# A change to a kernel

A Trainium2 kernel in raw Bass. Each change is traced through the code before it is run; then its result is given, and at the end why.

## The inputs

From the reference program:

~~~python
kernel_name = 'mk_cond_seq_d2_seqx_r4_13ce27'
~~~

The reference program's inputs, by name, type and shape:

~~~text
x: float32 [16, 256, 256]
cond_1024: float32 [16, 256]
mask_BxSxSx11_ik0: int32 [16, 256, 256, 11]
L0_cond_W_self: float32 [256, 512]
L0_cond_b_self: float32 [256]
L0_cond_w_bias: float32 [11]
L0_cond_b_bias: float32 []
L0_cond_Wq: float32 [2, 256, 256]
L0_cond_bq: float32 [2, 256]
L0_cond_Wk: float32 [2, 256, 256]
L0_cond_bk: float32 [2, 256]
L0_cond_Wout: float32 [2, 16, 16, 256]
L0_cond_bout: float32 [2, 256]
L1_cond_mat_qkv_w: float32 [768, 256]
L1_cond_q_bias: float32 [256]
L1_cond_v_bias: float32 [256]
L1_cond_scale_mul: float32 [1, 16, 1, 1]
L1_cond_proj_w: float32 [256, 256]
L1_cond_proj_b: float32 [256]
L1_cond_ada_w: float32 [1536, 256]
L1_cond_ada_b: float32 [1536]
L1_cond_fc1_w: float32 [1024, 256]
L1_cond_fc1_b: float32 [1024]
L1_cond_fc2_w: float32 [256, 1024]
L1_cond_fc2_b: float32 [256]
~~~

## The kernel

This version passes the check below. Parts that the changes do not touch are left out, as marked.

~~~python
from contextlib import ExitStack
import concourse.bass as bass
from concourse import mybir
from concourse.alu_op_type import AluOpType as ALU
F32 = mybir.dt.float32
BF16 = mybir.dt.bfloat16
I32 = mybir.dt.int32
ACT = mybir.ActivationFunctionType
AX_X = mybir.AxisListType.X
P = 128
B, N, F = 16, 256, 256
T = N // P
C2 = F // P
H, HD = 16, 16
HT = P // HD
M, L = 20, 11
G4 = 4 * M
DFF = 1024
NEG = -9000000000000000.0
LN_EPS = 1e-06
NORM_EPS2 = 1e-24
MAX_SCALE_MUL = 4.605170185988092
SEED = 1597463007.0
SLOT = 16
NSLOT = 6
KROWS = NSLOT * SLOT
Q_PARTS = (0, 0, 0, 1, 1, 2)
K_PARTS = (0, 1, 2, 0, 1, 0)
def ge(eng, sem, value):
    if not isinstance(value, int) or value > 0:
        eng.wait_ge(sem, value)
def turns(turn, eng, stages):
    def peeled(i):
        turn(*(i - back if 0 <= i - back < B else None for back in range(stages)), i % 2)
    for i in range(5):
        peeled(i)
    with eng.Fori(0, (B - 6) // 2) as i:
        turn(*(i * 2 + 5 - back for back in range(stages)), 1)
        turn(*(i * 2 + 6 - back for back in range(stages)), 0)
    for i in range(B - 1, B + stages - 1):
        peeled(i)
def loads(b, par):
    return (b - par) * 8 + 16
def following(f):
    return None if f is None or (isinstance(f, int) and f == B - 1) else f + 1
def build(nc, t):
    with ExitStack() as top:
        def alloc(scope, name, shape, dt=F32):
            return scope.enter_context(nc.sbuf_tensor(name, shape, dt))
        def sems(scope, *names):
            return [scope.enter_context(nc.semaphore(n)) for n in names]
        ps = top.enter_context(nc.psum_tensor("ps", [P, 8, 512], F32))
# ... lines 53 to 72 left out
        LATE = 9 * 16
        with ExitStack() as graph:
# ... lines 75 to 85 left out
            with ExitStack() as setup:
# ... lines 87 to 109 left out
                def _(sp):
                    sp.dma_start(condT[:], t["condT"].rearrange("(k p) b -> p k b", p=P)).then_inc(first_in, 16)
                    sp.dma_start(w_c[:], t["w_selfT"][F:2 * F, :].rearrange("(k p) n -> p k n", p=P)).then_inc(first_in, 16)
                    sp.dma_start(w_x[:], t["w_selfT"][0:F, :].rearrange("(k p) n -> p k n", p=P)).then_inc(first_in, 16)
                    for k in range(C2):
                        sp.dma_start(x20[:, k, :].rearrange("p (b m) -> p b m", m=M),
                                     t["xT"][k * P:(k + 1) * P, :].rearrange("p (b n) -> p b n", b=B)[:, :, 0:M]
                                     ).then_inc(first_in, 16)
                    sp.dma_start(w_k[:], t["w_kT"].rearrange("d (k p) n -> p d k n", p=P)).then_inc(kv_in, 16)
                    sp.dma_start(w_o[:], t["w_oT"].rearrange("d (k p) n -> p d k n", p=P)).then_inc(kv_in, 16)
                    sp.dma_start(w_ada[:], t["w_adaT"].rearrange("(k p) n -> p k n", p=P)).then_inc(ada_in, 16)
                    sp.dma_start(w_q[:], t["w_qT"].rearrange("d (k p) n -> p d k n", p=P)).then_inc(kv_in, 16)
                    sp.wait_ge(kv_in, 48)
                    sp.wait_ge(small_in, 9 * 16)
                @block.gpsimd
                def _(pool):
                    nc.gpsimd.memset(ident[:], 0.0).then_inc(chain, 1)
                    nc.gpsimd.memset(head_of_row[:], 1.0).then_inc(chain, 1)
                    nc.gpsimd.memset(ones[:], 1.0).then_inc(consts_set, 1)
                    nc.gpsimd.memset(neg_half[:], -0.5).then_inc(consts_set, 1)
                    nc.gpsimd.memset(ln_eps[:], LN_EPS).then_inc(consts_set, 1)
                    nc.gpsimd.memset(zero[:], 0.0).then_inc(consts_set, 1)
                    pool.wait_ge(chain, 2)
                    nc.gpsimd.affine_select(out=ident[:], in_=ident[:], compare_op=ALU.not_equal, fill=1.0, base=0,
                                            pattern=[[-1, P]], channel_multiplier=1).then_inc(consts_set, 1)
                    nc.gpsimd.affine_select(out=head_of_row[:], in_=head_of_row[:], compare_op=ALU.is_ge, fill=0.0,
                                            base=0, pattern=[[-HD, HT]], channel_multiplier=1).then_inc(chain, 1)
                    pool.wait_ge(chain, 3)
                    nc.gpsimd.affine_select(out=head_of_row[:], in_=head_of_row[:], compare_op=ALU.is_ge, fill=0.0,
                                            base=HD - 1, pattern=[[HD, HT]], channel_multiplier=-1).then_inc(consts_set, 1)
                    pool.wait_ge(consts_set, 5)
                    nc.gpsimd.tensor_copy(ident_b[:], ident[:]).then_inc(consts_set, 1)
                @block.scalar
                def _(act):
# ... lines 144 to 161 left out
                    for c in range(2 * C2):
# ... lines 163 to 165 left out
                        act.wait_ge(kv_mm, 2 * c + 2)
                        nc.scalar.activation(v_all[:, c, :], ps[:, 5, 0:B * M], ACT.Copy).then_inc(kv_out, 1)
                @block.vector
                def _(dve):
# ... lines 170 to 197 left out
                    for j in range(6 * C2):
                        scaled = 2 * C2 <= j < 4 * C2
                        nc.vector.tensor_scalar(ada[:, j, :], ps[:, 6, j * B:(j + 1) * B], b_ada[:, j:j + 1],
                                                1.0 if scaled else 0.0, ALU.add, ALU.add).then_inc(ada_out, 1)
                @block.tensor
                def _(pe):
# ... lines 204 to 242 left out
        with ExitStack() as ffn:
            ffn_block(nc, ffn, t, alloc, sems, ps, dict(
                x_res=x_res, ident=ident, neg_half=neg_half, ln_eps=ln_eps, zero=zero, w_fc1=w_fc1, w_fc2=w_fc2, ada=ada, b_fc1=b_fc1, b_fc2=b_fc2))
def halves(ps, bank):
    return ps[:, bank, :].rearrange("p (a n) -> p a n", a=2)
def graph_block(nc, scope, t, alloc, sems, ps, g):
# ... lines 249 to 281 left out
    def feat_at(b):
        return x_res[:, bass.ds(b * T, T), :]
    @block.sync
    def _(sp):
        def turn(f, b, c, par):
            if f is not None:
                ge(sp, feat_mm, f - 1)
                sp.dma_start(xT[:, par], t["xT"][:, bass.ds(f * N, N)].rearrange("(k p) n -> p k n", p=P)).then_inc(xT_in[par], 16)
                ge(sp, lab_w, f - 1)
                ge(sp, cnt_made, f - 1)
                sp.dma_start(adj[:, par].rearrange("p (t e) -> p t e", t=T),
                             t["adj"][bass.ds(f * N, N), :].rearrange("(t p) e -> p t e", p=P)).then_inc(adj_in[par], 16)
            if b is not None:
                ge(sp, x_made, b - 1)
                sp.dma_start(x_in[:, 1 - par], t["x"][bass.ds(b * N, N), :].rearrange("(t p) f -> p t f", p=P)
                             ).then_inc(x_arrived[1 - par], 16)
        turns(turn, sp, 3)
    @block.gpsimd
    def _(pool):
        own = head_of_row[:].unsqueeze(2).broadcast_to([P, HT, M])
        def shift(b, par, d):
            pool.wait_ge(max_made, 2 * b + d + 1)
            nc.gpsimd.tensor_tensor(scores[:, par, d], scores[:, par, d], row_max[:, d].unsqueeze(3).broadcast_to([P, T, H, M]),
                                    ALU.subtract).then_inc(shifted, 1)
        def normalise(b, par, d):
            pool.wait_ge(rec_made, 2 * b + d + 1)
            nc.gpsimd.tensor_tensor(scores[:, par, d], scores[:, par, d], inverse[:, d].unsqueeze(3).broadcast_to([P, T, H, M]),
                                    ALU.mult).then_inc(norm_made, 1)
        def turn(f, b, c, par):
            if b is not None:
                ge(pool, vt_mm, 2 * b)
                for k in range(2 * C2):
                    nc.gpsimd.tensor_tensor(v_masked[:, k], v_all[:, k, bass.ds(b * M, M)].unsqueeze(1).broadcast_to([P, HT, M]),
                                            own, ALU.mult).then_inc(vm_made, 1)
                shift(b, 1 - par, 0)
            if f is not None:
                ge(pool, aff_mm, 2 * (f - 1))
                for k in range(2 * C2):
                    nc.gpsimd.tensor_tensor(k_blocks[:, par, k], k_all[:, k, bass.ds(f * M, M)].unsqueeze(1).broadcast_to([P, HT, M]),
                                            own, ALU.mult).then_inc(kb_made, 1)
            if b is not None:
                shift(b, 1 - par, 1)
                normalise(b, 1 - par, 0)
                normalise(b, 1 - par, 1)
        turns(turn, pool, 3)
    @block.scalar
    def _(act):
        def exponentials(b, par, d):
            act.wait_ge(shifted, 2 * b + d + 1)
            nc.scalar.activation(scores[:, par, d], scores[:, par, d], ACT.Exp).then_inc(exp_made, 1)
        def take_queries(f, par, d):
            act.wait_ge(q_mm, 2 * f + d + 1)
            for k in range(C2):
                nc.scalar.activation(qT[:, par, d, k, :], halves(ps, 2 + d)[:, k, :], ACT.Identity,
                                     bias=b_q[:, d, k:k + 1], scale=float(HD) ** -0.5).then_inc(q_out, 1)
        def take_weights(c, d):
            act.wait_ge(wT_mm, 2 * c + d + 1)
            ge(act, pv_mm, c)
            nc.scalar.activation(weightT[:, d], ps[0:G4, 6:8, :].rearrange("p t (c n) -> p t c n", c=4),
                                 ACT.Copy).then_inc(wT_out, 1)
        def turn(f, b, c, par):
            if f is not None:
                act.wait_ge(nz_made, f + 1)
                ge(act, feat_out, f)
                for k in range(C2):
                    nc.scalar.activation(cond[:, k, :], nz[:], ACT.Identity, bias=b_self[:, k:k + 1],
                                         scale=q_cond[:, k, bass.ds(f, 1)]).then_inc(cond_made, 1)
            if c is not None:
                take_weights(c, 0)
                take_weights(c, 1)
            if f is not None:
                take_queries(f, par, 0)
            if b is not None:
                exponentials(b, 1 - par, 0)
                act.wait_ge(vt_mm, 2 * b + 2)
                ge(act, pv_mm, b - 1)
                nc.scalar.activation(v_blocks[:, 1 - par], ps[0:G4, 0, :].rearrange("p (c v) -> p c v", v=64),
                                     ACT.Copy).then_inc(vb_made, 1)
                exponentials(b, 1 - par, 1)
            if f is not None:
                ge(act, aff_mm, 2 * (f - 1))
                take_queries(f, par, 1)
        turns(turn, act, 3)
    @block.vector
    def _(dve):
# ... lines 367 to 376 left out
        def nonzero(f):
            dve.wait_ge(sums_mm, f + 1)
            ge(dve, cond_made, C2 * f)
            nc.vector.tensor_scalar(nz[:], halves(ps, 4)[:, 0, :], 0.0, None, ALU.not_equal).then_inc(nz_made, 1)
        def features(f):
            dve.wait_ge(feat_mm, f + 1)
            dve.wait_ge(cond_made, C2 * (f + 1))
            nc.vector.tensor_tensor(feat_at(f), halves(ps, 1), cond[:], ALU.add).then_inc(feat_out, 1)
        def label_products(f, par):
            dve.wait_ge(adj_in[par], loads(f, par))
# ... lines 387 to 406 left out
        def take_output(c):
            dve.wait_ge(pv_mm, c + 1)
            ge(dve, out_mm, c)
            for k in range(C2):
                nc.vector.scalar_tensor_tensor(out=outT[:, k, :], in0=halves(ps, 1)[:, k, :], scalar=b_out_sum[:, k:k + 1],
                                               in1=feat_at(c)[:, k, :], op0=ALU.add, op1=ALU.add).then_inc(outT_made, 1)
        def residual(c, par):
            dve.wait_ge(out_mm, c + 1)
            dve.wait_ge(x_arrived[par], loads(c, par))
            dve.wait_ge(outT_made, C2 * (c + 1))
            nc.vector.scalar_tensor_tensor(
                out=x_res[:, bass.ds(c * T, T), :].rearrange("p t f -> p (t f)"), in0=ps[:, 0, :], scalar=0.0,
                in1=x_in[:, par].rearrange("p t f -> p (t f)"), op0=ALU.max, op1=ALU.add).then_inc(x_made, 1)
        def turn(f, b, c, par):
            if f is not None:
                nonzero(f)
                features(f)
            if b is not None:
                raw_scores(b, 1 - par, 0)
            if f is not None:
                label_products(f, par)
            if b is not None:
                raw_scores(b, 1 - par, 1)
            if c is not None:
                take_output(c)
            if b is not None:
                sums(b, 1 - par, 0)
            if f is not None:
                label_sums(f, par)
            if b is not None:
                sums(b, 1 - par, 1)
            if f is not None:
                edge_biases(f, par)
            if c is not None:
                residual(c, par)
        turns(turn, dve, 3)
    @block.tensor
    def _(pe):
        def raw_scores(b, par, d):
# ... lines 446 to 448 left out
            if d == 0:
                pe.wait_ge(nz_made, B if following(b) is None else b + 2)
                pe.wait_ge(vm_made, 2 * C2 * (b + 1))
                ge(pe, x_made, b - 1)
# ... lines 453 to 495 left out
        def output_channels(c, par, fronts):
            pe.wait_ge(wT_out, 2 * c + 2)
            pe.wait_ge(feat_out, fronts)
            pe.wait_ge(vb_made, c + 1)
            for m in range(C2):
                for d in range(2):
                    for j in range(2):
                        mm = nc.tensor.matmul(halves(ps, 1)[64 * j:64 * j + 64, m, :], v_blocks[:, par, 2 * (C2 * d + m) + j, :],
                                              weightT[:, d, :, 2 * m + j, :], start=(d == 0), stop=(d == 1))
            mm.then_inc(pv_mm, 1)
        def output_tokens(c, backs):
            pe.wait_ge(outT_made, C2 * (c + 1))
            pe.wait_ge(vb_made, backs)
            for tt in range(T):
                for k in range(C2):
                    mm = nc.tensor.transpose(ps[:, 0, (C2 * tt + k) * P:(C2 * tt + k + 1) * P], outT[:, k, tt * P:(tt + 1) * P],
                                             ident[:])
            mm.then_inc(out_mm, 1)
        def turn(f, b, c, par):
            if f is not None:
                row_sums(f, par)
                features(f, par)
            if c is not None:
                weights_of(c, par, 0)
            if b is not None:
                raw_scores(b, 1 - par, 0)
                values_transposed(b, 0)
            if c is not None:
                weights_of(c, par, 1)
            if f is not None:
                queries(f, 0)
            if b is not None:
                raw_scores(b, 1 - par, 1)
                values_transposed(b, 1)
            if c is not None:
                output_channels(c, par, B if f is None else f + 1)
            if f is not None:
                queries(f, 1)
            if c is not None:
                output_tokens(c, B if b is None else b + 1)
        turns(turn, pe, 3)
def norm_stats(nc, x_res, b, stats, stats_made):
    for tt in range(T):
        nc.vector.bn_stats(stats[:, tt, :], x_res[:, bass.ds(b * T + tt, 1), :].rearrange("p a f -> p (a f)")).then_inc(stats_made, 1)
def norm_moments(nc, stats, mean_var, mv_made):
    for tt in range(T):
        nc.vector.bn_aggr(mean_var[:, tt, :], stats[:, tt, :]).then_inc(mv_made, 1)
def norm_root(pool, nc, b, mean_var, g, var_eps, rstd, mv_made, eps_made, rstd_made):
    pool.wait_ge(mv_made, T * (b + 1))
    nc.gpsimd.tensor_tensor(var_eps[:], mean_var[:, :, 1], g["ln_eps"][:], ALU.add).then_inc(eps_made, 1)
    pool.wait_ge(eps_made, b + 1)
    nc.gpsimd.tensor_tensor(rstd[:], var_eps[:], g["neg_half"][:], ALU.pow).then_inc(rstd_made, 1)
def attention_block(nc, scope, t, alloc, sems, ps, g):
# ... lines 549 to 551 left out
    HH = T * 2 * H
    parts_dram = nc.dram_tensor("parts_dram", (2, HT, 3, HD, C2 * N), BF16, kind="Internal").ap()
    stats = alloc(scope, "stats", [P, T, 6])
    mean_var = alloc(scope, "mean_var", [P, T, 2])
# ... lines 556 to 567 left out
    parts = alloc(scope, "parts", [P, 2, 3, C2 * N], BF16)
    rest = alloc(scope, "rest", [P, 2, C2 * N])
    q_stack = alloc(scope, "q_stack", [KROWS + 1, 2, H, N], BF16)
    k_stack = alloc(scope, "k_stack", [KROWS + 1, 2, H, N], BF16)
# ... lines 572 to 580 left out
    b_gated = alloc(scope, "b_gated", [P, C2, B])
    (stats_made, mv_made, eps_made, rstd_made, xhat_made, xt_mm, x1_out, qk_mm, qk_out, v_mm, v_out, sq_made, ss_made,
     root_step, qkn_made, qkt_mm, high_made, rest_made, mid_made, low_made, parts_out, stack_in, s_mm, max_made, m_mm, m_out,
     m_low_in, m_high_in, st_mm, exp_made, pv_mm, os_out, otok_mm, den_made, otok_made, ot_mm, ot_out, proj_mm, proj_out,
     res_mm, res_made, consts, gated_bias) = sems(
        scope, "stats_made", "mv_made", "eps_made", "rstd_made", "xhat_made", "xt_mm", "x1_out", "qk_mm", "qk_out", "v_mm",
        "v_out", "sq_made", "ss_made", "root_step", "qkn_made", "qkt_mm", "high_made", "rest_made", "mid_made", "low_made",
        "parts_out", "stack_in", "s_mm", "max_made_a", "m_mm", "m_out", "m_low_in", "m_high_in", "st_mm", "exp_made_a",
        "pv_mm_a", "os_out", "otok_mm", "den_made", "otok_made", "ot_mm", "ot_out", "proj_mm", "proj_out", "res_mm",
        "res_made", "consts", "gated_bias")
    m_row_in = (m_low_in, m_high_in)
    block = scope.enter_context(nc.Block())
    SLOTS = 10
    ROW_GROUPS = 16
    FIRST = (0, 0, 1, 2, 4, 6, 8, 10, 12, 14, 16)
    def groups(s):
        return range(FIRST[s], FIRST[s + 1])
    def group_bank(n):
        return 3 + (n if n < 10 else n + 1) % 3
    def maxima_bank(i):
        return 3 + (10, 17)[i] % 3
    @block.sync
    def _(sp):
        def turn(f, b, c, d, par):
            if f is None:
                return
            ge(sp, stack_in, f * (9 * 16))
            for part, made in enumerate((high_made, mid_made, low_made)):
                for w in range(2):
                    sp.wait_ge(made, 2 * f + w + 1)
                    sp.dma_start(parts_dram[w, :, part], parts[:, w, part]).then_inc(parts_out, 16)
            sp.wait_ge(parts_out, 6 * 16 * (f + 1))
            ge(sp, st_mm, f * 8 - 8)
            def rows(stack, at, n):
                return stack[at * SLOT:(at + n) * SLOT, par].rearrange("p (h c) n -> p h (c n)", c=C2)
            def whole(w, part, n):
                return parts_dram[w, :, part:part + n].rearrange("h a d x -> (a d) h x")
            for slot, part in enumerate(Q_PARTS):
                sp.dma_start(rows(q_stack, slot, 1), whole(0, part, 1)).then_inc(stack_in, 16)
            for slot, n in ((0, 3), (3, 2), (5, 1)):
                sp.dma_start(rows(k_stack, slot, n), whole(1, 0, n)).then_inc(stack_in, 16)
        turns(turn, sp, 4)
    @block.gpsimd
    def _(pool):
        nc.gpsimd.memset(v_ones[:], 1.0).then_inc(consts, 1)
        pool.wait_ge(consts, 1)
        nc.gpsimd.memset(k_stack[KROWS:KROWS + 1], 1.0).then_inc(consts, 1)
        pool.wait_ge(consts, 2)
        norm_root(pool, nc, 0, mean_var, g, var_eps, rstd, mv_made, eps_made, rstd_made)
        def turn(f, b, c, d, par):
            ahead = following(f)
            if ahead is not None:
                norm_root(pool, nc, ahead, mean_var, g, var_eps, rstd, mv_made, eps_made, rstd_made)
            if f is not None:
                for w in range(2):
                    pool.wait_ge(mid_made, 2 * f + w + 1)
                    nc.gpsimd.tensor_tensor(parts[:, w, 2, :], rest[:, w, :], parts[:, w, 1, :], ALU.subtract).then_inc(low_made, 1)
        turns(turn, pool, 4)
    @block.scalar
    def _(act):
        def shift_scale(n, par):
            act.wait_ge(xt_mm, n + 1)
            ge(act, v_mm, n - 1)
            for k in range(C2):
                nc.scalar.activation(x1T[:, par, k, :], halves(ps, 1)[:, k, :], ACT.Identity,
                                     bias=ada[:, 4 * C2 + k, bass.ds(n, 1)],
                                     scale=ada[:, 2 * C2 + k, bass.ds(n, 1)]).then_inc(x1_out, 1)
        def square(f, tt):
            act.wait_ge(qk_out, T * f + tt + 1)
            ge(act, ss_made, f)
            nc.scalar.activation(squares[:, tt, :], qk[:, tt, :], ACT.Square).then_inc(sq_made, 1)
        def take_v(b, par):
            act.wait_ge(v_mm, b + 1)
            ge(act, pv_mm, 4 * (b - 1))
            if isinstance(b, int):
                ge(act, consts, 2)
            nc.scalar.activation(v_ones[:, par, :, :, 0:HD], halves(ps, 0).rearrange("p t (h d) -> p t h d", d=HD),
                                 ACT.Copy).then_inc(v_out, 1)
        def take_maxima(b, par, i):
            act.wait_ge(m_mm, 2 * b + i + 1)
            ge(act, m_row_in[i], 16 * b)
            nc.scalar.activation(neg_maxT[:, i, :], ps[0:HT, maxima_bank(i), 0:N // 2].bitcast(BF16), ACT.Copy).then_inc(m_out, 1)
            act.wait_ge(m_out, 2 * b + i + 1)
            act.dma_start(q_stack[KROWS:KROWS + 1, par, HT * i:HT * (i + 1)], neg_maxT[:, i, :]).then_inc(m_row_in[i], 16)
        def probabilities(c, s):
            act.wait_ge(st_mm, 8 * c + s + 1)
            ge(act, pv_mm, 4 * c + s // 2 - 1)
            nc.scalar.activation(probsT[:, s % 4, :], ps[:, 6:8, :].rearrange("p a n -> p (a n)"),
                                 ACT.Exp).then_inc(exp_made, 1)
        def take_sums(c, i):
            act.wait_ge(pv_mm, 4 * c + 2 * i + 2)
            ge(act, otok_mm, c)
            nc.scalar.activation(o_sumsT[:, i, :], ps[:, 2, :], ACT.Copy).then_inc(os_out, 1)
        def add_bias_v(d):
            act.wait_ge(ot_mm, d + 1)
            ge(act, proj_mm, d)
            for k in range(C2):
                nc.scalar.activation(oT[:, k, :], halves(ps, 0)[:, k, :], ACT.Identity, bias=b_v[:, k:k + 1]).then_inc(ot_out, 1)
        def gate(d):
            act.wait_ge(proj_mm, d + 1)
            ge(act, res_mm, d)
            if isinstance(d, int):
                ge(act, gated_bias, C2)
            for k in range(C2):
                nc.scalar.activation(projT[:, k, :], halves(ps, 1)[:, k, :], ACT.Identity, bias=b_gated[:, k, bass.ds(d, 1)],
                                     scale=ada[:, k, bass.ds(d, 1)]).then_inc(proj_out, 1)
        def turn(f, b, c, d, par):
            for s in range(SLOTS):
                if f is not None and s == 2:
                    square(f, 1)
                if c is not None and s < 8:
                    probabilities(c, s)
                if f is not None and s == 1:
                    square(f, 0)
                if b is not None and s == 2:
                    take_v(b, 1 - par)
                if f is not None and s == 4:
                    ge(act, parts_out, 6 * 16 * f)
                    for w in range(2):
                        act.wait_ge(qkt_mm, 2 * f + w + 1)
                        nc.scalar.activation(parts[:, w, 0, :], ps[:, w, :], ACT.Copy).then_inc(high_made, 1)
                if f is not None and s == 5:
                    for w in range(2):
                        act.wait_ge(rest_made, 2 * f + w + 1)
                        nc.scalar.activation(parts[:, w, 1, :], rest[:, w, :], ACT.Copy).then_inc(mid_made, 1)
                if b is not None and s == 7:
                    take_maxima(b, 1 - par, 0)
                if d is not None and s == 7:
                    add_bias_v(d)
                if c is not None and s == 6:
                    take_sums(c, 0)
                if d is not None and s == 8:
                    gate(d)
            if following(f) is not None:
                shift_scale(following(f), 1 - par)
            if c is not None:
                take_sums(c, 1)
            if b is not None:
                take_maxima(b, 1 - par, 1)
        shift_scale(0, 0)
        turns(turn, act, 4)
    @block.vector
    def _(dve):
        def normalise(n):
            dve.wait_ge(rstd_made, n + 1)
            ge(dve, xt_mm, n)
            for tt in range(T):
                nc.vector.tensor_scalar(x_hat[:, tt, :], x_res[:, bass.ds(n * T + tt, 1), :].rearrange("p a f -> p (a f)"),
                                        mean_var[:, tt, 0:1], rstd[:, tt:tt + 1], ALU.subtract, ALU.mult).then_inc(xhat_made, 1)
        def take_qk(f, tt):
            dve.wait_ge(qk_mm, T * f + tt + 1)
            ge(dve, sq_made, T * f)
            nc.vector.tensor_tensor(qk[:, tt, :], ps[:, tt, :], bias_qk[:], ALU.add).then_inc(qk_out, 1)
        STEPS = 14
        def link(f, n, ins):
            ins.then_inc(root_step, 1)
            dve.wait_ge(root_step, f * STEPS + n)
        def sum_squares(f):
            dve.wait_ge(sq_made, T * (f + 1))
            nc.vector.tensor_reduce(sum_sq[:], squares[:].rearrange("p t (h d) -> p (t h) d", d=HD), AX_X,
                                    ALU.add).then_inc(ss_made, 1)
        def first_guess(f):
            dve.wait_ge(ss_made, f + 1)
            link(f, 1, nc.vector.tensor_scalar(sum_sq[:], sum_sq[:], NORM_EPS2, None, ALU.max))
            nc.vector.tensor_scalar(minus_half[:], sum_sq[:], -0.5, None, ALU.mult).then_inc(root_step, 1)
            link(f, 3, nc.vector.tensor_scalar(root[0][:].bitcast(I32), sum_sq[:].bitcast(I32), 1, None, ALU.arith_shift_right))
            link(f, 4, nc.vector.tensor_scalar(root[1][:].bitcast(I32), root[0][:].bitcast(I32), -1.0, SEED, ALU.mult, ALU.add))
        def newton(f, n):
            old, new = root[(n + 1) % 2], root[n % 2]
            link(f, 3 * n + 5, nc.vector.tensor_tensor(root_sq[:], old[:], old[:], ALU.mult))
            link(f, 3 * n + 6, nc.vector.tensor_tensor(root_err[:], root_sq[:], minus_half[:], ALU.mult))
            link(f, 3 * n + 7, nc.vector.scalar_tensor_tensor(out=new[:], in0=root_err[:], scalar=1.5, in1=old[:],
                                                              op0=ALU.add, op1=ALU.mult))
        def unit_qk(f):
            norm = root[0]
            by = norm[:].rearrange("p (t w h) -> p t w h", t=T, w=2)
            link(f, STEPS, nc.vector.tensor_tensor(by[:, :, 0, :], by[:, :, 0, :], head_scale[:].unsqueeze(1).broadcast_to([P, T, H]),
                                                   ALU.mult))
            ge(dve, qkt_mm, 2 * f)
            nc.vector.tensor_tensor(qkn[:].rearrange("p t (h d) -> p (t h) d", d=HD), qk[:].rearrange("p t (h d) -> p (t h) d", d=HD),
                                    norm[:].unsqueeze(2).broadcast_to([P, HH, HD]), ALU.mult).then_inc(qkn_made, 1)
        def maxima(b, n):
            if n == 0:
                ge(dve, m_mm, 2 * b)
            dve.wait_ge(s_mm, ROW_GROUPS * b + n + 1)
            pair, tt = n // 2, n % 2
            nc.vector.tensor_reduce(neg_max[:, tt, 2 * pair:2 * pair + 2], halves(ps, group_bank(n)), AX_X, ALU.max,
                                    negate=True).then_inc(max_made, 1)
        def rests(f):
            for w in range(2):
                dve.wait_ge(high_made, 2 * f + w + 1)
                ge(dve, low_made, 2 * f)
                nc.vector.tensor_tensor(rest[:, w, :], ps[:, w, :], parts[:, w, 0, :], ALU.subtract).then_inc(rest_made, 1)
        def divide(d):
            dve.wait_ge(otok_mm, d + 1)
            places = ps[:, 0:2, :].rearrange("p t (g d) -> p t g d", d=2 * HD)
            nc.vector.reciprocal(denom[:], places[:, :, :, HD]).then_inc(den_made, 1)
            dve.wait_ge(den_made, d + 1)
            ge(dve, ot_mm, d)
            for tt in range(T):
                nc.vector.tensor_tensor(o_tok[:, tt, :].rearrange("p (c h d) -> p h c d", c=C2, d=HD),
                                        places[:, tt, :, 0:HD].rearrange("p (h c) d -> p h c d", c=C2),
                                        denom[:, tt, :].rearrange("p (h c) -> p h c", c=C2).unsqueeze(3).broadcast_to([P, HT, C2, HD]),
                                        ALU.mult).then_inc(otok_made, 1)
        def residual(d):
            dve.wait_ge(res_mm, d + 1)
            x = x_res[:, bass.ds(d * T, T), :].rearrange("p t f -> p (t f)")
            nc.vector.tensor_tensor(x, ps[:, 0, :], x, ALU.add).then_inc(res_made, 1)
        norm_stats(nc, x_res, 0, stats, stats_made)
        dve.wait_ge(stats_made, T)
        norm_moments(nc, stats, mean_var, mv_made)
        normalise(0)
        dve.wait_ge(g["late_weights"], g["LATE"])
        for k in range(C2):
            nc.vector.tensor_scalar(b_gated[:, k, :], ada[:, k, :], b_proj[:, k:k + 1], None, ALU.mult).then_inc(gated_bias, 1)
        def turn(f, b, c, d, par):
            ahead = following(f)
            for s in range(SLOTS):
                if f is not None and s < 2:
                    take_qk(f, s)
                if ahead is not None and s == 1:
                    norm_stats(nc, x_res, ahead, stats, stats_made)
                    dve.wait_ge(stats_made, T * (f + 2))
                if f is not None and s == 5:
                    rests(f)
                for n in (groups(s) if b is not None else ()):
                    maxima(b, n)
                    if f is not None and n == 2:
                        newton(f, 0)
                        newton(f, 1)
                if ahead is not None and s == 3:
                    norm_moments(nc, stats, mean_var, mv_made)
                if f is not None and s == 2:
                    sum_squares(f)
                    first_guess(f)
                if f is not None and s == 3:
                    if b is None:
                        newton(f, 0)
                        newton(f, 1)
                    newton(f, 2)
                    unit_qk(f)
                if d is not None and s == 6:
                    divide(d)
                if ahead is not None and s == 7:
                    normalise(ahead)
            if d is not None:
                residual(d)
        turns(turn, dve, 4)
    @block.tensor
    def _(pe):
        pe.wait_ge(g["late_weights"], g["LATE"])
        def norm_transposed(n, d):
            pe.wait_ge(xhat_made, T * (n + 1))
            if d is not None:
                pe.wait_ge(proj_out, C2 * (d + 1))
            else:
                ge(pe, rest_made, 2 * n)
            for tt in range(T):
                for k in range(C2):
                    mm = nc.tensor.transpose(halves(ps, 1)[:, k, tt * P:(tt + 1) * P], x_hat[:, tt, k * P:(k + 1) * P], ident[:])
            mm.then_inc(xt_mm, 1)
        def make_qk(f, par, tt):
            pe.wait_ge(x1_out, C2 * (f + 1))
            if tt == 0:
                ge(pe, res_made, f - 3)
                if isinstance(f, int):
                    ge(pe, rest_made, 2 * f)
            for k in range(C2):
                mm = nc.tensor.matmul(ps[:, tt, :], x1T[:, par, k, tt * P:(tt + 1) * P], w_qkv[:, k, 0:2 * F],
                                      start=(k == 0), stop=(k == C2 - 1))
            mm.then_inc(qk_mm, 1)
        def make_v(b, par, f):
            if f is not None:
                pe.wait_ge(qk_out, T * f + 1)
            else:
                ge(pe, res_made, b - 2)
            for tt in range(T):
                for k in range(C2):
                    mm = nc.tensor.matmul(halves(ps, 0)[:, tt, :], x1T[:, par, k, tt * P:(tt + 1) * P], w_qkv[:, k, 2 * F:3 * F],
                                          start=(k == 0), stop=(k == C2 - 1))
            mm.then_inc(v_mm, 1)
        def row_scores(b, par, n):
            if n == 0:
                pe.wait_ge(stack_in, 9 * 16 * (b + 1))
            if n == 12:
                pe.wait_ge(m_out, 2 * b + 1)
            elif n == 2:
                ge(pe, m_out, 2 * b)
            else:
                ge(pe, max_made, ROW_GROUPS * b + n - (1 if n < 2 or 10 <= n <= 11 else 2))
            pair, tt = n // 2, n % 2
            for j in range(2):
                mm = nc.tensor.matmul(halves(ps, group_bank(n))[:, j, :],
                                      q_stack[0:KROWS, par, 2 * pair + j, tt * P:(tt + 1) * P], k_stack[0:KROWS, par, 2 * pair + j, :],
                                      start=True, stop=True)
            mm.then_inc(s_mm, 1)
        def max_transposed(b, i):
            pe.wait_ge(max_made, ROW_GROUPS * b + 8 * (i + 1))
            for tt in range(T):
                mm = nc.tensor.transpose(ps[0:HT, maxima_bank(i), tt * P // 2:(tt + 1) * P // 2].bitcast(BF16),
                                         neg_max[:, tt, HT * i:HT * (i + 1)], ident_b[:])
            mm.then_inc(m_mm, 1)
        def split_qk(f):
            pe.wait_ge(qkn_made, f + 1)
            ge(pe, v_out, f)
            for w in range(2):
                for tt in range(T):
                    for k in range(C2):
                        mm = nc.tensor.transpose(halves(ps, w)[:, k, tt * P:(tt + 1) * P],
                                                 qkn[:, tt, w * F + k * P:w * F + (k + 1) * P], ident[:])
                mm.then_inc(qkt_mm, 1)
        def col_scores(c, par, s):
            if s % 4 == 0:
                pe.wait_ge(m_row_in[s // 4], 16 * (c + 1))
            ge(pe, exp_made, 8 * c + s)
            for j in range(2):
                place = 2 * s + j
                for kt in range(T):
                    mm = nc.tensor.matmul(ps[:, 6 + j, kt * N:(kt + 1) * N], k_stack[:, par, place, kt * P:(kt + 1) * P],
                                          q_stack[:, par, place, :], start=True, stop=True)
            mm.then_inc(st_mm, 1)
        def values(c, par, hg):
            if hg % 2 == 0:
                ge(pe, os_out, 2 * c + hg // 2)
            pe.wait_ge(exp_made, 8 * c + 2 * hg + 2)
            for kt in range(T):
                for j in range(4):
                    place = 4 * hg + j
                    mm = nc.tensor.matmul(halves(ps, 2)[32 * j:32 * j + 32, hg % 2, :],
                                          v_ones[:, par, kt, HT * (place % 2) + place // 2, :],
                                          probsT[:, (2 * hg + j // 2) % 4, (j % 2) * 2 * N + kt * N:(j % 2) * 2 * N + (kt + 1) * N],
                                          start=(kt == 0), stop=(kt == T - 1))
            mm.then_inc(pv_mm, 1)
        def output_tokens(d, f):
            pe.wait_ge(os_out, 2 * (d + 1))
            if f is not None:
                pe.wait_ge(rest_made, 2 * (f + 1))
            else:
                pe.wait_ge(v_out, B)
                ge(pe, res_made, d)
                ge(pe, proj_out, C2 * d)
            for tt in range(T):
                for hg in range(4):
                    o = (hg % 2) * N + tt * P
                    mm = nc.tensor.transpose(ps[:, tt, hg * P:(hg + 1) * P], o_sumsT[:, hg // 2, o:o + P], ident[:])
            mm.then_inc(otok_mm, 1)
        def output_channels(d):
            pe.wait_ge(otok_made, T * (d + 1))
            for tt in range(T):
                for k in range(C2):
                    mm = nc.tensor.transpose(halves(ps, 0)[:, k, tt * P:(tt + 1) * P], o_tok[:, tt, k * P:(k + 1) * P], ident[:])
            mm.then_inc(ot_mm, 1)
        def project(d):
            pe.wait_ge(ot_out, C2 * (d + 1))
            for m in range(C2):
                for k in range(C2):
                    mm = nc.tensor.matmul(halves(ps, 1)[:, m, :], w_proj[:, k, m * P:(m + 1) * P], oT[:, k, :],
                                          start=(k == 0), stop=(k == C2 - 1))
            mm.then_inc(proj_mm, 1)
        def residual(d):
            pe.wait_ge(proj_out, C2 * (d + 1))
            for tt in range(T):
                for k in range(C2):
                    mm = nc.tensor.transpose(ps[:, 0, (C2 * tt + k) * P:(C2 * tt + k + 1) * P], projT[:, k, tt * P:(tt + 1) * P],
                                             ident[:])
            mm.then_inc(res_mm, 1)
        def turn(f, b, c, d, par):
            for s in range(SLOTS):
                if c is not None and s < 8:
                    col_scores(c, par, s)
                for n in (groups(s) if b is not None else ()):
                    if n == 10:
                        max_transposed(b, 0)
                    row_scores(b, 1 - par, n)
                if f is not None and s < 2:
                    make_qk(f, par, s)
                if b is not None and s == 2:
                    make_v(b, 1 - par, f)
                if f is not None and s == 4:
                    split_qk(f)
                if d is not None and s == 6:
                    output_tokens(d, f)
                if d is not None and s == 7:
                    output_channels(d)
                if c is not None and s % 2 == 1 and s > 1:
                    values(c, par, s // 2 - 1)
                if d is not None and s == 8:
                    project(d)
                if d is not None and s == 9:
                    residual(d)
                if following(f) is not None and s == 9:
                    norm_transposed(following(f), d)
            if b is not None:
                max_transposed(b, 1)
        norm_transposed(0, None)
        turns(turn, pe, 4)
def ffn_block(nc, scope, t, alloc, sems, ps, g):
    x_res, ident, ada = g["x_res"], g["ident"], g["ada"]
    w_fc1, w_fc2, b_fc1, b_fc2 = g["w_fc1"], g["w_fc2"], g["b_fc1"], g["b_fc2"]
    DT = DFF // P
    stats = alloc(scope, "stats_f", [P, T, 6])
    mean_var = alloc(scope, "mean_var_f", [P, T, 2])
    var_eps = alloc(scope, "var_eps_f", [P, T])
    rstd = alloc(scope, "rstd_f", [P, T])
# ... lines 985 to 988 left out
    result = alloc(scope, "result", [P, 2, T * F])
    (stats_made, mv_made, eps_made, rstd_made, xhat_made, xt_mm, x2_out, fc1_mm, gelu_made, fc2_mm, outT_made, out_mm,
     result_made) = sems(
        scope, "stats_made_f", "mv_made_f", "eps_made_f", "rstd_made_f", "xhat_made_f", "xt_mm_f", "x2_out", "fc1_mm",
# ... lines 993 to 996 left out
    def _(sp):
        def turn(f, b, c, par):
            if c is not None:
                sp.wait_ge(result_made, c + 1)
                sp.dma_start(t["out"][bass.ds(c * N, N), :].rearrange("(t p) f -> p t f", p=P),
                             result[:, par, :].rearrange("p (t f) -> p t f", t=T)).then_inc(stored[par], 16)
        turns(turn, sp, 3)
        for par in range(2):
            sp.wait_ge(stored[par], 16 * (B // 2))
    @block.gpsimd
    def _(pool):
        norm_root(pool, nc, 0, mean_var, g, var_eps, rstd, mv_made, eps_made, rstd_made)
        def turn(f, b, c, par):
            if following(f) is not None:
                norm_root(pool, nc, following(f), mean_var, g, var_eps, rstd, mv_made, eps_made, rstd_made)
        turns(turn, pool, 3)
    @block.scalar
    def _(act):
        def shift_scale(n):
            act.wait_ge(xt_mm, n + 1)
            ge(act, fc1_mm, DT // 2 * n)
            for k in range(C2):
                nc.scalar.activation(x2T[:, k, :], halves(ps, 0)[:, k, :], ACT.Identity, bias=ada[:, 5 * C2 + k, bass.ds(n, 1)],
                                     scale=ada[:, 3 * C2 + k, bass.ds(n, 1)]).then_inc(x2_out, 1)
        def turn(f, b, c, par):
            if f is None:
                return
            ge(act, fc2_mm, f - 1)
            for m in range(DT):
                if m == DT - 2 and following(f) is not None:
                    shift_scale(following(f))
                if m % 2 == 0:
                    act.wait_ge(fc1_mm, DT // 2 * f + m // 2 + 1)
                nc.scalar.activation(hidden[:, par, m, :], halves(ps, 1 + m // 2)[:, m % 2, :], ACT.Gelu,
                                     bias=b_fc1[:, m:m + 1]).then_inc(gelu_made, 1)
        shift_scale(0)
        turns(turn, act, 3)
    @block.vector
    def _(dve):
        def normalise(n):
            dve.wait_ge(rstd_made, n + 1)
            ge(dve, xt_mm, n)
            for tt in range(T):
                nc.vector.tensor_scalar(x_hat[:, tt, :], x_res[:, bass.ds(n * T + tt, 1), :].rearrange("p a f -> p (a f)"),
                                        mean_var[:, tt, 0:1], rstd[:, tt:tt + 1], ALU.subtract, ALU.mult).then_inc(xhat_made, 1)
        def turn(f, b, c, par):
            ahead = following(f)
            if ahead is not None:
                norm_stats(nc, x_res, ahead, stats, stats_made)
                dve.wait_ge(stats_made, T * (f + 2))
            if c is not None:
                dve.wait_ge(fc2_mm, c + 1)
                ge(dve, out_mm, c)
                for k in range(C2):
                    nc.vector.tensor_scalar(outT[:, k, :], halves(ps, 5)[:, k, :], b_fc2[:, k:k + 1],
                                            ada[:, C2 + k, bass.ds(c, 1)], ALU.add, ALU.mult).then_inc(outT_made, 1)
            if ahead is not None:
                norm_moments(nc, stats, mean_var, mv_made)
            if c is not None:
                dve.wait_ge(out_mm, c + 1)
                ge(dve, stored[par], loads(c, par) - 16)
                nc.vector.tensor_tensor(result[:, par, :], ps[:, 6, :],
                                        x_res[:, bass.ds(c * T, T), :].rearrange("p t f -> p (t f)"), ALU.add).then_inc(result_made, 1)
            if ahead is not None:
                normalise(ahead)
        norm_stats(nc, x_res, 0, stats, stats_made)
        dve.wait_ge(stats_made, T)
        norm_moments(nc, stats, mean_var, mv_made)
        normalise(0)
        turns(turn, dve, 3)
    @block.tensor
    def _(pe):
        def norm_transposed(n):
            pe.wait_ge(xhat_made, T * (n + 1))
            ge(pe, x2_out, C2 * n)
            for tt in range(T):
                for k in range(C2):
                    mm = nc.tensor.transpose(halves(ps, 0)[:, k, tt * P:(tt + 1) * P], x_hat[:, tt, k * P:(k + 1) * P], ident[:])
            mm.then_inc(xt_mm, 1)
# ... lines 1076 to 1101 left out
        def turn(f, b, c, par):
            for m in range(DT):
                if f is not None:
                    hidden_of(f, m)
                if c is not None and m == 3:
                    back_to_tokens(c)
            if following(f) is not None:
                norm_transposed(following(f))
            if b is not None:
                output(b, 1 - par)
        norm_transposed(0)
        turns(turn, pe, 3)
def kernel(x, cond_1024, mask_BxSxSx11_ik0, L0_cond_W_self, L0_cond_b_self, L0_cond_w_bias, L0_cond_b_bias, L0_cond_Wq,
# ... lines 1115 to 1140 left out
    for name, a in arrays.items():
        a = np.ascontiguousarray(a)
        sent[f"in_{name}"] = a
        tensors[name] = nc.dram_tensor(f"in_{name}", a.shape, mybir.dt.from_np(a.dtype), kind="ExternalInput").ap()
    tensors["out"] = nc.dram_tensor("out_x", (B * N, F), F32, kind="ExternalOutput").ap()
# ... lines 1146 to 1149 left out
~~~

## The check

Each version is built for the chip and then run in the instruction-level simulator with its race detector on. The run must end, and the outputs must be finite and agree with the reference within bounds. A version can fail by a data race, a semaphore race, a deadlock, NaN or inf, wrong values, a read of memory that it has not written, or a refusal by the build. The simulator fills memory that was never written with NaN and refuses most reads of bytes that still belong to an earlier tile.

## Change 1, to the kernel above

~~~diff
--- before.py
+++ after.py
@@ -592,7 +592,7 @@
     block = scope.enter_context(nc.Block())
     SLOTS = 10
     ROW_GROUPS = 16
-    FIRST = (0, 0, 1, 2, 4, 6, 8, 10, 12, 14, 16)
+    FIRST = (0, 0, 0, 1, 3, 5, 7, 9, 12, 14, 16)
     def groups(s):
         return range(FIRST[s], FIRST[s + 1])
     def group_bank(n):
@@ -686,31 +686,31 @@
                                      scale=ada[:, k, bass.ds(d, 1)]).then_inc(proj_out, 1)
         def turn(f, b, c, d, par):
             for s in range(SLOTS):
-                if f is not None and s == 2:
+                if f is not None and s == 1:
                     square(f, 1)
                 if c is not None and s < 8:
                     probabilities(c, s)
-                if f is not None and s == 1:
+                if f is not None and s == 0:
                     square(f, 0)
                 if b is not None and s == 2:
                     take_v(b, 1 - par)
-                if f is not None and s == 4:
+                if d is not None and s == 4:
+                    add_bias_v(d)
+                if f is not None and s == 5:
                     ge(act, parts_out, 6 * 16 * f)
                     for w in range(2):
                         act.wait_ge(qkt_mm, 2 * f + w + 1)
-                        nc.scalar.activation(parts[:, w, 0, :], ps[:, w, :], ACT.Copy).then_inc(high_made, 1)
-                if f is not None and s == 5:
+                        nc.scalar.activation(parts[:, w, 0, :], ps[:, 1 - w, :], ACT.Copy).then_inc(high_made, 1)
+                if f is not None and s == 6:
                     for w in range(2):
                         act.wait_ge(rest_made, 2 * f + w + 1)
                         nc.scalar.activation(parts[:, w, 1, :], rest[:, w, :], ACT.Copy).then_inc(mid_made, 1)
+                if c is not None and s == 6:
+                    take_sums(c, 0)
+                if d is not None and s == 7:
+                    gate(d)
                 if b is not None and s == 7:
                     take_maxima(b, 1 - par, 0)
-                if d is not None and s == 7:
-                    add_bias_v(d)
-                if c is not None and s == 6:
-                    take_sums(c, 0)
-                if d is not None and s == 8:
-                    gate(d)
             if following(f) is not None:
                 shift_scale(following(f), 1 - par)
             if c is not None:
@@ -770,7 +770,7 @@
             for w in range(2):
                 dve.wait_ge(high_made, 2 * f + w + 1)
                 ge(dve, low_made, 2 * f)
-                nc.vector.tensor_tensor(rest[:, w, :], ps[:, w, :], parts[:, w, 0, :], ALU.subtract).then_inc(rest_made, 1)
+                nc.vector.tensor_tensor(rest[:, w, :], ps[:, 1 - w, :], parts[:, w, 0, :], ALU.subtract).then_inc(rest_made, 1)
         def divide(d):
             dve.wait_ge(otok_mm, d + 1)
             places = ps[:, 0:2, :].rearrange("p t (g d) -> p t g d", d=2 * HD)
@@ -796,35 +796,33 @@
         def turn(f, b, c, d, par):
             ahead = following(f)
             for s in range(SLOTS):
-                if f is not None and s < 2:
-                    take_qk(f, s)
+                if f is not None and s == 0:
+                    take_qk(f, 0)
+                    take_qk(f, 1)
                 if ahead is not None and s == 1:
                     norm_stats(nc, x_res, ahead, stats, stats_made)
                     dve.wait_ge(stats_made, T * (f + 2))
-                if f is not None and s == 5:
-                    rests(f)
+                if f is not None and s == 3:
+                    newton(f, 0)
+                    newton(f, 1)
                 for n in (groups(s) if b is not None else ()):
                     maxima(b, n)
-                    if f is not None and n == 2:
-                        newton(f, 0)
-                        newton(f, 1)
-                if ahead is not None and s == 3:
-                    norm_moments(nc, stats, mean_var, mv_made)
                 if f is not None and s == 2:
                     sum_squares(f)
                     first_guess(f)
+                if d is not None and s == 3:
+                    divide(d)
                 if f is not None and s == 3:
-                    if b is None:
-                        newton(f, 0)
-                        newton(f, 1)
                     newton(f, 2)
                     unit_qk(f)
-                if d is not None and s == 6:
-                    divide(d)
+                if ahead is not None and s == 4:
+                    norm_moments(nc, stats, mean_var, mv_made)
+                if f is not None and s == 5:
+                    rests(f)
                 if ahead is not None and s == 7:
                     normalise(ahead)
-            if d is not None:
-                residual(d)
+                if d is not None and s == 8:
+                    residual(d)
         turns(turn, dve, 4)
     @block.tensor
     def _(pe):
@@ -834,7 +832,7 @@
             if d is not None:
                 pe.wait_ge(proj_out, C2 * (d + 1))
             else:
-                ge(pe, rest_made, 2 * n)
+                ge(pe, rest_made, 2 * n - 1)
             for tt in range(T):
                 for k in range(C2):
                     mm = nc.tensor.transpose(halves(ps, 1)[:, k, tt * P:(tt + 1) * P], x_hat[:, tt, k * P:(k + 1) * P], ident[:])
@@ -880,13 +878,16 @@
                 mm = nc.tensor.transpose(ps[0:HT, maxima_bank(i), tt * P // 2:(tt + 1) * P // 2].bitcast(BF16),
                                          neg_max[:, tt, HT * i:HT * (i + 1)], ident_b[:])
             mm.then_inc(m_mm, 1)
-        def split_qk(f):
+        def split_qk(f, d):
             pe.wait_ge(qkn_made, f + 1)
-            ge(pe, v_out, f)
             for w in range(2):
+                if w == 1:
+                    ge(pe, v_out, f)
+                    if d is not None:
+                        pe.wait_ge(ot_out, C2 * (d + 1))
                 for tt in range(T):
                     for k in range(C2):
-                        mm = nc.tensor.transpose(halves(ps, w)[:, k, tt * P:(tt + 1) * P],
+                        mm = nc.tensor.transpose(halves(ps, 1 - w)[:, k, tt * P:(tt + 1) * P],
                                                  qkn[:, tt, w * F + k * P:w * F + (k + 1) * P], ident[:])
                 mm.then_inc(qkt_mm, 1)
         def col_scores(c, par, s):
@@ -913,10 +914,11 @@
             mm.then_inc(pv_mm, 1)
         def output_tokens(d, f):
             pe.wait_ge(os_out, 2 * (d + 1))
-            if f is not None:
-                pe.wait_ge(rest_made, 2 * (f + 1))
+            pe.wait_ge(v_out, B if following(d + 2) is None else d + 3)
+            if f is not None:
+                pe.wait_ge(qk_out, T * (f + 1))
             else:
-                pe.wait_ge(v_out, B)
+                pe.wait_ge(rest_made, 2 * B)
                 ge(pe, res_made, d)
                 ge(pe, proj_out, C2 * d)
             for tt in range(T):
@@ -930,15 +932,19 @@
                 for k in range(C2):
                     mm = nc.tensor.transpose(halves(ps, 0)[:, k, tt * P:(tt + 1) * P], o_tok[:, tt, k * P:(k + 1) * P], ident[:])
             mm.then_inc(ot_mm, 1)
-        def project(d):
+        def project(d, f):
             pe.wait_ge(ot_out, C2 * (d + 1))
+            if f is not None:
+                pe.wait_ge(rest_made, 2 * f + 1)
             for m in range(C2):
                 for k in range(C2):
                     mm = nc.tensor.matmul(halves(ps, 1)[:, m, :], w_proj[:, k, m * P:(m + 1) * P], oT[:, k, :],
                                           start=(k == 0), stop=(k == C2 - 1))
             mm.then_inc(proj_mm, 1)
-        def residual(d):
+        def residual(d, f):
             pe.wait_ge(proj_out, C2 * (d + 1))
+            if f is not None:
+                pe.wait_ge(rest_made, 2 * (f + 1))
             for tt in range(T):
                 for k in range(C2):
                     mm = nc.tensor.transpose(ps[:, 0, (C2 * tt + k) * P:(C2 * tt + k + 1) * P], projT[:, k, tt * P:(tt + 1) * P],
@@ -952,23 +958,24 @@
                     if n == 10:
                         max_transposed(b, 0)
                     row_scores(b, 1 - par, n)
-                if f is not None and s < 2:
-                    make_qk(f, par, s)
+                if f is not None and s == 0:
+                    make_qk(f, par, 0)
+                    make_qk(f, par, 1)
                 if b is not None and s == 2:
                     make_v(b, 1 - par, f)
-                if f is not None and s == 4:
-                    split_qk(f)
-                if d is not None and s == 6:
+                if d is not None and s == 3:
                     output_tokens(d, f)
-                if d is not None and s == 7:
+                if d is not None and s == 4:
                     output_channels(d)
+                if f is not None and s == 5:
+                    split_qk(f, d)
                 if c is not None and s % 2 == 1 and s > 1:
                     values(c, par, s // 2 - 1)
+                if d is not None and s == 7:
+                    project(d, f)
                 if d is not None and s == 8:
-                    project(d)
-                if d is not None and s == 9:
-                    residual(d)
-                if following(f) is not None and s == 9:
+                    residual(d, f)
+                if following(f) is not None and s == 8:
                     norm_transposed(following(f), d)
             if b is not None:
                 max_transposed(b, 1)
~~~

### Trace

1. The hunks, in order.
- `FIRST`: row groups move later. Slot 2 holds n=0, slot 3 n=1,2, slot 4 n=3,4, slot 5 n=5,6, slot 6 n=7,8, slot 7 n=9,10,11, slot 8 n=12,13, slot 9 n=14,15.
- ScalarE turn: squares at slots 0 and 1, `add_bias_v` at 4, high parts at 5 (bank `1 - w`), mid parts at 6, `gate` at 7.
- `rests`: reads bank `1 - w`.
- VectorE turn: both `take_qk` at 0, `divide` at 3, `norm_moments` at 4, `residual` at 8.
- `norm_transposed`: the `rest_made` wait drops to `2 * n - 1`.
- `split_qk`: q into bank 1, k into bank 0; `v_out` and `ot_out` waited at w=1.
- `output_tokens`: new waits on `v_out`, `qk_out`, `rest_made`.
- `project` (bank 1) and `residual` (bank 0): new `rest_made` waits.
- TensorE turn: new slots for these helpers.

2. Build-time expressions. In turn i, f=i, b=i-1, c=i-2, d=i-3. The peeled turns are 0..4 and 15..18; the loop covers 5..14. `following(d + 2)` gets an int in peeled turns and a loop expression otherwise, and the `isinstance` test handles both. Values: turn 3 waits `v_out` ≥ 3; turn 15 (d=12) 15; turn 16 (d=13, d+2=15) B=16; turn 17 (d=14, d+2=16) is not caught by `f == B - 1`, so the wait is `d + 3` = 17.

3. Can `v_out` reach 17? `take_v(b)` increments it once for each b in 0..15, so it ends at 16. `following(16)` returns 17, not None, and `pe.wait_ge(v_out, 17)` in `output_tokens(14, None)` is never met. Turn 18 would ask for 18. TensorE stops at slot 3 of turn 17 on every schedule that gets there. What remains is whether an earlier turn fails first.

4. Bank 1 in a middle turn (f=6, b=5, d=3).
- `make_qk(6, 1)` writes it after `x1_out` ≥ 14, the ScalarE read of the previous transposed content.
- `take_qk` reads it after `qk_mm` ≥ 14.
- `output_tokens` waits `qk_out` ≥ 14.
- `divide` reads after `otok_mm` ≥ 4.
- `split_qk` w=0 waits `qkn_made` ≥ 7, and `output_channels` before it waited `otok_made` ≥ 8, which both `divide` products supply.
- The high copy waits `qkt_mm` ≥ 13; `rests` w=0 waits `high_made` ≥ 13.
- `project` waits `rest_made` ≥ 13.
- `gate` waits `proj_mm` ≥ 4; `norm_transposed` waits `proj_out` ≥ 8.
Each hand-over has its own semaphore. For d None, turn 0 calls `norm_transposed(1)` with `rest_made` ≥ 1, which is the bank 1 read. That suffices.

5. Bank 0 in the same turn.
- `make_qk(6, 0)` waits `res_made` ≥ 3, the residual of d=2.
- `make_v` waits `qk_out` ≥ 13.
- `output_tokens` waits `v_out` ≥ 6, from `take_v(5)` of this turn.
- `output_channels` waits `otok_made` ≥ 8.
- `split_qk` w=1 waits `ot_out` ≥ 8.
- `rests` w=1 waits `high_made` ≥ 14; TensorE `residual` waits `rest_made` ≥ 14.
In early turns `make_qk` keeps `rest_made` ≥ 2f. In turn 0, `split_qk` w=0 rests on `qkn_made` ≥ 1, which follows `ss_made`, `sq_made` ≥ 2 and `qk_out` ≥ 2. Turn 16 (f None): `make_v` waits `res_made` ≥ 13, and `output_tokens` waits `v_out` ≥ 16, `rest_made` ≥ 32, `proj_out` ≥ 26, all reachable.

6. Banks 3 to 5. `group_bank` gives n=0..9 the banks 3,4,5,3,4,5,3,4,5,3 and n=10..15 the banks 5,3,4,5,3,4; maxima use 4 and 5. The order on TensorE is the same sequence as before. `max_transposed(b, 0)` into bank 4 waits `max_made` ≥ 8 (n=7), n=10 waits 9 (n=8), n=11 waits 10 (n=9), n=12 waits `m_out`. These waits count groups, not slots, so the new `FIRST` leaves them valid.

7. Does a cycle form in a middle turn?
- Slots 0 and 1: TensorE `col_scores(c, 0)`, both `make_qk`; VectorE both `take_qk`; ScalarE `probabilities(c, 0)`, `square(f, 0)`, `square(f, 1)`. `col_scores(c, 1)` needs only the first exponential.
- Slot 2: `row_scores` n=0, `make_v`; ScalarE `probabilities(c, 2)`, `take_v`; VectorE `maxima` 0, `sum_squares`.
- Slot 3: `row_scores` n=1 needs `max_made` ≥ 16b, n=2 needs `m_out` ≥ 2b from the previous turn. `output_tokens` needs `os_out` ≥ 2(d+1) from the previous turn. VectorE then runs `divide` and `unit_qk`.
- Slot 4: `col_scores(c, 4)`, `output_channels`; ScalarE `probabilities(c, 4)`, `add_bias_v`.
- Slot 5: TensorE runs n=5,6 (`max_made` 3, 4), then `split_qk`. VectorE runs maxima 5,6, then `rests`. `probabilities(c, 5)` needs `pv_mm` ≥ 4c+1 from slot 3. `values` hg=1 needs exponentials up to 4.
- Slot 6: n=7,8 need maxima up to 5, done before `rests`. ScalarE `probabilities(c, 6)` needs `pv_mm` ≥ 4c+2 from slot 5, then mids and `take_sums`.
- Slot 7: n=10 needs maxima 8 (VectorE slot 6), n=11 needs maxima 9 (first in VectorE slot 7). `values` hg=2 needs `os_out` 2c+1, then `project`. ScalarE `gate` follows `project`, and `take_maxima` follows `gate`.
- Slot 8: n=12 needs that `m_out`, which depends only on slot 7 work. `residual` and `norm_transposed` follow; `normalise(ahead)` ran in VectorE slot 7. VectorE `residual` waits `res_mm`, while n=14,15 need maxima 11,12, issued ahead of it.
Every wait points backwards, so turns up to 16 advance.

8. SBUF reuse.
- `qk`: `take_qk(f)` overwrites what the `qkn` product of f-1 read. `x1_out` ≥ 2(f+1) follows ScalarE's high copies of f-1, which follow `qkt_mm` and `qkn_made`.
- `parts[:, w, 0]`: guarded by `parts_out` ≥ 96f. `rest`: guarded by `low_made` ≥ 2f.
- `oT`, `projT`, `o_tok`: their `proj_mm`, `res_mm` and `ot_mm` waits are unchanged.
- `o_sumsT`: `take_sums(c)` waits `otok_mm` ≥ c, now met earlier.
- `denom`: the reciprocal of d follows `otok_mm` ≥ d+1, after TensorE waited `otok_made` for d-1.
- `mean_var`: `norm_moments` follows the `normalise` of the previous turn, ordered through `xhat_made`, `xt_mm`, `x1_out`, `qk_mm`, which VectorE waits on in slot 0.
- `sum_sq` and `root`: the Newton steps keep the order 0, 1, 2, so `root_step` counts still match `STEPS` = 14.
- `x1T`: `shift_scale(n)` waits `v_mm` ≥ n-1, as `make_v` supplies.

9. The lines left out lie in the graph and feed-forward blocks and in allocations; none is seen to bear on `v_out`, whose only printed increment is in `take_v`.

10. Weighing. Steps 4 to 8 found an ordering semaphore for each moved PSUM and SBUF access through turn 16, so a race remains only a small possibility. The fault of step 3 is certain: TensorE waits for `v_out` ≥ 17 against 16 increments, and VectorE `divide(14)` and ScalarE `add_bias_v(14)` stall behind it. The forecast is a deadlock in turn 17 of the attention block.

Verdict before the run: it deadlocks (chance of passing: 2 in 100).

### Result

The version deadlocked.

~~~text
DeadlockException: Deadlock detected!
simulate(): machine quiescent with 6 timeline(s) still parked — deadlock:
  The program has branches, so an instruction said to be still to come may never run.
  Core 0: PE is stuck at I-5667 (EventSemaphore, just before kernel.py:927): v_out (Sem167) is 16 and must be >= 17. Everything found on this core that adds to it has run; ACT I-3057 (Activation, kernel.py:657) is the last in program order.
  Core 0: SP is stuck at I-5791 (EventSemaphore, just before kernel.py:1008): barrier_Pool_Activation_PE_DVE_SP_release (Sem97) is 0 and must be >= 1. PL I-5794 (EventSemaphore, just before kernel.py:545) would add 4, but comes 1 instruction after I-5793, where PL is stuck; 1 more instruction would add to it.
  Core 0: PL is stuck at I-5793 (EventSemaphore, just before kernel.py:545): barrier_Pool_Activation_PE_DVE_SP_gather (Sem96) is 1 and must be >= 4. SP I-6812 (Drain, just after kernel.py:1008) would add 1, but comes 20 instructions after I-5791, where SP is stuck; 6 more instructions would add to it.
  Core 0: ACT is stuck at I-3111 (EventSemaphore, just before kernel.py:668): st_mm (Sem185) is 124 and must be >= 125. PE I-5692 (Matmult, kernel.py:900) would add 1, but comes 23 instructions after I-5667, where PE is stuck; 3 more instructions would add to it.
  Core 0: DVE is stuck at I-4087 (Reciprocal, kernel.py:777): otok_mm (Sem189) is 14 and must be >= 15. PE I-5676 (Matmult, kernel.py:927) would add 1, but comes 9 instructions after I-5667, where PE is stuck; 1 more instruction would add to it.
~~~

## Trying a fix

Step 3 found this fault. PE I-5667 is the `v_out` wait of `output_tokens(14, None)`, held at 16 and asking 17; DVE's `otok_mm` 14 and ACT's `st_mm` 124 stall behind it. The cap can depend on `f` being None, covering d=13, 14 and 15.

~~~diff
--- before.py
+++ after.py
@@ -915,5 +915,5 @@
         def output_tokens(d, f):
             pe.wait_ge(os_out, 2 * (d + 1))
-            pe.wait_ge(v_out, B if following(d + 2) is None else d + 3)
+            pe.wait_ge(v_out, B if f is None else d + 3)
             if f is not None:
                 pe.wait_ge(qk_out, T * (f + 1))
~~~

With `f` present the wait stays d+3, at most 15. In turns 16, 17 and 18 it is 16, which `take_v(15)` reaches, so every bank 0 hand-over keeps its wait. Turns 17 and 18 then run for the first time; their `proj_out`, `res_made`, `ot_out` and `os_out` waits point to work already issued or independent. The remaining risk is a race or wrong value in those turns or in the feed-forward block, judged small. Chance of passing: 93 in 100.

The patched version passed the check.

The run confirms that turns 17 and 18 and the feed-forward block finish with correct outputs and no reported race; the patched version was not run on a chip. The patch cures the fault and gives up no part of the change: where `f` is present the wait is still `d + 3`, and in the tail it asks for exactly the last `take_v`. The moved slots and banks ran only together, so no hunk is proven alone.

## Why change 1 failed

The rule comes from the code: a wait above the total of increments is never met. Before the change `output_tokens` waited for `v_out` ≥ `B` wherever `f` was None, so all three tail turns had a reachable count; with `f` present it waited on `rest_made` instead.

A chip would hang too (not run); the Trainium skill, Debugging Trainium Hangs, lists unsatisfiable semaphore waits as a cause of hangs.

The trace in hindsight. Step 3 decided it, from the values of step 2, and the message confirms it.

Step 10 is false in "ScalarE `add_bias_v(14)` stall behind it". In slot 4 ScalarE issues `probabilities(15, 4)` first and stops there, on `st_mm`; `add_bias_v(14)` is not reached. The VectorE stall in `divide(14)` is as forecast.

The race that step 10 kept as a small possibility was not reported: the failing run reached turn 17, and the patched version, with only this wait altered, passed in the simulator. Step 9 rested on left-out lines, and its account of where they lie is too narrow: lines 1115 to 1140 and 1146 to 1149 belong to `kernel`. Its conclusion about `v_out` holds; the message settles it, since everything that adds to `v_out` had run.

To carry over. When a change adds a wait whose value runs ahead of a late pipeline stage, such as `d + 3`, evaluate it in every peeled tail turn and compare it with the total number of increments. A cap written as an equality test on the last index covers one turn only.
